# A change to a kernel

A Trainium2 kernel in raw Bass. Each change is traced through the code before it is run; then its result is given, and at the end why.

## The inputs

From the reference program:

~~~python
kernel_name = 'mk_sandwich_d1_jaxref_r4_f09347'
_drawn_inputs = setup_inputs
def setup_inputs(seed: int=0):
    np.random.seed(seed)
    _w = jnp.asarray
    def _L0_attn_setup():
        import jax, jax.numpy as jnp
        import numpy as np
        B, L, D, H = (4, 1024, 512, 16)
        HD = D // H
        EPS = 1e-09
        def phi(x):
            return jax.nn.elu(x) + 1.0
        key = jax.random.key(seed)
        k1, k2, k3 = jax.random.split(key, 3)
        x = jax.random.normal(k1, (B, L, D), dtype=jnp.float32)
        W_qkv = jax.random.normal(k2, (3 * D, D), dtype=jnp.float32) * D ** (-0.5)
        W_out = jax.random.normal(k3, (D, D), dtype=jnp.float32) * D ** (-0.5)
        return {'x': x, 'W_qkv': W_qkv, 'W_out': W_out}
    _L0_attn_in = _L0_attn_setup()
    def _L0_ffn_setup():
        import jax, jax.numpy as jnp
        import numpy as np
        GROUP_SIZE = 64
        def ternary_quant(w_fp32, g=GROUP_SIZE):
            w = w_fp32.astype(jnp.bfloat16)
            w_g = w.reshape(-1, g)
            scale = jnp.clip(jnp.mean(jnp.abs(w_g), axis=-1, keepdims=True), 1e-08, None)
            q = jnp.clip(jnp.round(w_g / scale), -1, 1)
            w_hat = (q * scale).reshape(w.shape)
            return w + jax.lax.stop_gradient(w_hat - w)
        def rms_norm(x):
            eps = jnp.finfo(x.dtype).eps.astype(jnp.float32)
            xf = x.astype(jnp.float32)
            inv = jax.lax.rsqrt(jnp.mean(xf * xf, axis=-1, keepdims=True) + eps)
            return (xf * inv).astype(x.dtype)
        key = jax.random.key(seed)
        k1, k2, k3 = jax.random.split(key, 3)
        B, S, D = (2, 512, 512)
        H = 4 * D
        x = jax.random.normal(k1, (B, S, D), dtype=jnp.float32).astype(jnp.bfloat16)
        w_gate_up = jax.random.normal(k2, (2 * H, D), dtype=jnp.float32) * 0.02
        w_proj = jax.random.normal(k3, (D, H), dtype=jnp.float32) * 0.02
        return {'x': x, 'w_gate_up': w_gate_up, 'w_proj': w_proj}
    _L0_ffn_in = _L0_ffn_setup()
    _d = {'L0_attn_x': _L0_attn_in['x'], 'L0_attn_W_qkv': _L0_attn_in['W_qkv'], 'L0_attn_W_out': _L0_attn_in['W_out'], 'L0_ffn_w_gate_up': _L0_ffn_in['w_gate_up'], 'L0_ffn_w_proj': _L0_ffn_in['w_proj']}
    _x0 = _d['L0_attn_x']
    _d['L0_attn_x'] = jax.random.normal(jax.random.fold_in(jax.random.key(seed), 1), (4, 1024, 512), dtype=_x0.dtype)
    del _x0
    return _d
def setup_inputs(seed=0):
    import zlib
    import numpy as np
    out = dict(_drawn_inputs(seed))
    spreads = {}
    factors = {}
    for name, (base, spread) in spreads.items():
        noise = np.random.default_rng([zlib.crc32(name.encode()), seed]).standard_normal(out[name].shape)
        drawn = base * np.exp(spread * noise) if base else spread * noise
        out[name] = jnp.asarray(drawn.astype(out[name].dtype))
    for name, factor in factors.items():
        out[name] = (out[name] * factor).astype(out[name].dtype)
    return out
~~~

## The kernel

This version passes the check below. Parts that the changes do not touch are left out, as marked.

~~~python
from contextlib import ExitStack
import concourse.bass as bass
from concourse import mybir
F32 = mybir.dt.float32
F32R = mybir.dt.float32r
BF16 = mybir.dt.bfloat16
FP16 = mybir.dt.float16
ALU = mybir.AluOpType
ACT = mybir.ActivationFunctionType
AX_X = mybir.AxisListType.X
P = 128
EPS_LN = 1e-5
# ... lines 13 to 21 left out
def sandwich_kernel(nc, x_in, w_qkv, w_out, w_gu, w_proj, out):
    B, L, D = x_in.shape
    FF = w_proj.shape[1]
    KD = D // P
    N = 512
    NT = N // P
    NC = B * L // N
    NG = 3 * KD
    MT = FF // P
# ... lines 31 to 37 stand in the diff
    ctx = ExitStack()
    with ctx:
        base = (nc.sbuf_base + 31) // 32 * 32
        limit = nc.sbuf_usable_end
        place = {"at": base}
        def sb(name, shape, dt, offset=None):
# ... lines 44 to 52 left out
        def sem(name):
            return ctx.enter_context(nc.semaphore(name))
# ... lines 55 to 62 left out
        acc = sb("acc", [P, N], F32)
        acc_b = sb("acc_b", [P, N], F32)
# ... lines 65 to 70 left out
        at_outt = place["at"]
# ... lines 72 to 78 left out
        tk = sb("tk", [P, 2, N], F32)
        tr = sb("tr", [P, 2, N], F32)
        ts = sb("ts", [P, 2, N], F32)
        at_ht = place["at"]
        ht = sb("ht", [P, 2, N], F32)
        at_x3t_b = place["at"]
        x3t_b = sb("x3t_b", [P, 2, KD, N], FP16)
        xnt_b = sb("xnt_b", [P, 2, KD, N], F32R, at_wproj)
# ... lines 87 to 92 stand in the diff
            return set_c if s == 2 else (tq, tk, tr, ts)
        def xnt_of(c):
            return xnt_b if c == 1 else xnt
# ... lines 96 to 106 stand in the diff
        diag = sb("diag", [P, 2, P], BF16)
        row_max = sb("row_max", [P, MT, 2], F32)
        row_bound = sb("row_bound", [P, MT], F32)
        shrink = sb("shrink", [P, MT], F32)
# ... lines 111 to 125 left out
        x3t_last = sb("x3t_last", [P, 2, KD, N], FP16, at_outt)
        raw_a = [sb(f"raw_a{j}", [P, 3, D], F32, at_wproj + 4 * j * 3 * D) for j in range(KD)]
        raw_a.append(sb("raw_out", [P, KD, D], F32, at_wproj + 4 * KD * 3 * D))
        BATCHES = [("gu", 0), ("gu", 1)]
        for i in range(MT // 2):
            BATCHES += [("gu", m) for m in (2 * i + 2, 2 * i + 3) if m < MT] + [("proj", i)]
        NBATCH = len(BATCHES)
# ... lines 133 to 139 stand in the diff
        QW = 2 * N
        QG = QW // GROUP
        RAW = 3
        PARTS = 1
        RING = 6
        raw_q = sb("raw_q", [P, RAW, N], F32)
        gsc = sb("gsc", [P, RING, QG], BF16)
        grs = sb("grs", [P, RING, QG, 2], F32)
# ... lines 148 to 152 left out
        ps = [ctx.enter_context(nc.psum_tensor(f"bank{b}", [P, N], F32)) for b in range(8)]
        setup_done = sem("setup_done")
        raw_a_in = [sem(f"raw_a_in{i}") for i in range(KD + 1)]
        raw_q_in = [sem(f"raw_q_in{i}") for i in range(RAW)]
# ... lines 157 to 175 left out
        q_out = sem("q_out")
# ... lines 177 to 184 left out
        xt_hi, xt_lo = sem("xt_hi"), sem("xt_lo")
# ... lines 186 to 200 left out
        out_done = sem("out_done")
        o_kept = sem("o_kept")
        ln2_x = sem("ln2_x")
# ... lines 204 to 206 left out
        x3t_hi, x3t_lo = sem("x3t_hi"), sem("x3t_lo")
        FF_MAIN, FF_SECOND = ({name: sem(name + which) for name in (
# ... lines 209 to 211 left out
        ss_done = sem("ss_done")
# ... lines 213 to 215 left out
        def at(per_chunk, c, i):
            return per_chunk * c + (i + 1)
# ... lines 218 to 235 left out
        def wait_group_read(eng, c, g):
            j, part = divmod(g, 3)
            if part == 2:
                eng.wait_ge(kv_done, at(KD, c, j))
            else:
                eng.wait_ge(phi_act, at(2 * KD, c, 2 * j + part))
        def weight_tiles(first, last):
            for r in range(first, last):
                bank = ps[4 + r if r < 4 else r % 4]
                if r < NG:
                    j, part = divmod(r, 3)
# ... lines 247 to 274 left out
        def _(sp):
# ... lines 276 to 281 left out
            def load_halves(first, last):
                for n in range(first, last):
                    if n >= RAW:
                        sp.wait_ge(q_wb, n - RAW + 1)
# ... lines 286 to 289 left out
                    sp.dma_start(dst, src).then_inc(raw_q_in[n % RAW], 16)
            for t in range(NT):
                sp.dma_start(xn[:, t], x_ch[0][:, t]).then_inc(x0_in[t], 16)
            for i in range(KD + 1):
                load_raw(i)
            load_halves(0, RAW)
# ... lines 296 to 312 stand in the diff
            sp.dma_start(out_ch[0], xn[:]).then_inc(stored, 16)
            sp.wait_ge(stored, 16)
            sp.dma_start(xn[:], x_ch[3]).then_inc(x_loaded, 16)
# ... lines 316 to 339 left out
        def _(pe):
            def transpose_raw(first, last):
                for r, bank, _, _, _ in weight_tiles(first, last):
# ... lines 343 to 348 left out
                    elif r >= 4:
                        pe.wait_ge(xt_hi, r - 3)
                        pe.wait_ge(xt_lo, r - 3)
# ... lines 352 to 354 left out
            def transpose_x(c, tiles=range(KD), bank=lambda k: ps[k]):
                for k in tiles:
                    for t in range(NT):
                        if k == 0:
                            pe.wait_ge(xn1_ready, at(NT, c, t))
                        last = pe.transpose(bank(k)[:, t * P:(t + 1) * P], xn[:, t, k * P:(k + 1) * P], ident_f[:])
                    last.then_inc(t1_done, 1)
            def transpose_half(b, i):
                kind, m = BATCHES[b]
                turned = ident_b[:]
# ... lines 365 to 372 stand in the diff
                    pe.wait_ge(q_diag, m + 1)
                    turned = diag[:, m % 2]
                for n in range(KD):
                    cols = slice((i * KD + n) * P, (i * KD + n + 1) * P)
                    for part, w in enumerate(PLACES[b]):
                        last = pe.matmul(ps[3][:, n * P:(n + 1) * P], w[:, cols], turned, start=(part == 0), stop=(part == 1))
                last.then_inc(q_t, 1)
            def group(s, g, start=False):
                j, part = divmod(g, 3)
# ... lines 382 to 389 left out
            def transpose_x1(f, wait_bank, tiles=range(KD), first_bank=0):
                for i, k in enumerate(tiles):
                    wait_bank(k)
                    for t in range(NT):
                        if k == 0:
                            pe.wait_ge(xn3_ready, at(NT, f, t))
                        last = pe.transpose(ps[first_bank + i][:, t * P:(t + 1) * P], xn[:, t, k * P:(k + 1) * P], ident_f[:])
                    last.then_inc(t3_done, 1)
            def gate_up_unit(bank, x, m, which):
                first_row = which * FF + m * P
                for n in range(2 * KD):
                    part, k = divmod(n, KD)
# ... lines 402 to 404 left out
            def gate_up(f, m, single=MT, x=x3t):
                q, c = ffn(f)
                for which in range(2):
                    if m == 0 and which == 0:
                        pe.wait_ge(x3t_hi, KD * (f + 1))
                        pe.wait_ge(x3t_lo, KD * (f + 1))
# ... lines 411 to 415 left out
            def unit(f, m, which):
# ... lines 417 to 421 left out
                if m == 0 and which == 0:
                    pe.wait_ge(x3t_hi, KD * (f + 1))
                    pe.wait_ge(x3t_lo, KD * (f + 1))
                if f == 0:
                    pe.wait_ge(q_out, 2 * GU_AT[m] + 1 + which)
# ... lines 427 to 438 left out
            def project(f, k, att=True):
                q, c = ffn(f)
                wait_hid(f, k)
                if f == 0:
                    pe.wait_ge(q_out, 2 * (PROJ_AT[k // 2] + 1))
                for t in range(NT):
                    if k == 0 and f == 0:
                        pe.wait_ge(x3t_hi, at(KD, 1, t))
                        pe.wait_ge(x3t_lo, at(KD, 1, t))
# ... lines 448 to 452 left out
                last.then_inc(q["pr_done"], 1)
            def project_second(k):
# ... lines 455 to 457 left out
                last.then_inc(FF_SECOND["pr_done"], 1)
            def square_sums(f):
# ... lines 460 to 463 left out
                last.then_inc(ss_done, 1)
            def square_sums_of_step(s, do):
                if do.next:
                    pe.wait_ge(xt_hi, KD * (s + 2))
                    pe.wait_ge(xt_lo, KD * (s + 2))
                elif do.early:
                    pe.wait_ge(x3t_hi, KD * (s + 1))
                    pe.wait_ge(x3t_lo, KD * (s + 1))
                square_sums(s - 1)
            def project_att(s, t, bank=None):
# ... lines 474 to 480 left out
                last.then_inc(out_done, 1)
            def close(s, do):
# ... lines 483 to 492 left out
                for t in range(NT):
                    if do.next:
                        pe.wait_ge(xt_hi, at(KD, s + 1, t))
                        pe.wait_ge(xt_lo, at(KD, s + 1, t))
# ... lines 497 to 501 left out
            def step(s, do):
                f = s - 1
                q, c = ffn(f)
                if do.att:
                    for g in range(AHEAD if s == 3 else 0, NG):
                        if g == 0:
                            pe.wait_ge(xt_hi, KD * (s + 1))
                            pe.wait_ge(xt_lo, KD * (s + 1))
                        if g < 4:
                            pe.wait_ge(fin_x, at(NT, s - 2, g))
                        elif g < 8:
                            pe.wait_ge(ln2_x, at(NT, s - 1, g - 4))
# ... lines 514 to 518 left out
                for m in range(MT):
# ... lines 520 to 535 left out
                    if do.early and m == E_T3 + 1:
                        pe.wait_ge(x3t_hi, KD * s + 2)
                        transpose_x1(s, lambda k: pe.wait_ge(x3t_lo, at(KD, s, k - 2)), (2, 3), 2)
# ... lines 539 to 551 left out
            def attention_of_first():
# ... lines 553 to 555 left out
                pe.wait_ge(xt_hi, KD)
                pe.wait_ge(xt_lo, KD)
# ... lines 558 to 574 left out
            def attention_of_second():
                pe.wait_ge(xt_hi, 2 * KD)
                pe.wait_ge(xt_lo, 2 * KD)
                for g in range(NG):
# ... lines 579 to 581 left out
                        wait_group_read(pe, 1, g - 4)
                    group(1, g, start=True)
                    if g == 6:
                        pe.wait_ge(att_hi, KD)
# ... lines 586 to 603 stand in the diff
                            wait_group_read(pe, 1, 8 + t)
                            project_att(1, t, ps[4 + t])
                pe.wait_ge(ln2_x, 2 * NT)
# ... lines 607 to 613 stand in the diff
                    if last > first:
                        transpose_half(first, 1)
                    unit(1, m - BEHIND, 0)
                    transpose_half(last, int(last == first))
# ... lines 618 to 640 stand in the diff
                pe.wait_ge(xt_lo, 3 * KD)
                for g in range(3):
                    pe.wait_ge(fin_x, at(NT, 0, g))
                    group(2, g, start=True)
# ... lines 645 to 665 left out
                pe.wait_ge(xt_hi, 4 * KD)
                pe.wait_ge(xt_lo, 4 * KD)
# ... lines 668 to 683 left out
        def _(act):
# ... lines 685 to 688 left out
            def cast(b):
                wb = PLACES[b][0]
                if b >= RING:
                    act.wait_ge(q_t, 2 * (b - RING + 1))
                elif b < 4:
                    act.wait_ge(qkv_done, NG)
                else:
                    act.wait_ge(out_done, NT)
                for i in range(2):
                    n = 2 * b + i
                    act.wait_ge(raw_q_in[n % RAW], 16 * (n // RAW + 1))
                    act.activation(wb[:, i * N:(i + 1) * N], raw_q[:, n % RAW], ACT.Copy).then_inc(q_wb, 1)
            def put_half(b, i):
# ... lines 702 to 704 left out
                if kind == "gu":
                    act.activation(half_place(b, i), src, ACT.Copy).then_inc(q_out, 1)
                else:
# ... lines 708 to 710 left out
                    act.activation(half_place(b, i), src, ACT.Copy,
                                   scale=grow[:, 2 * n + i:2 * n + i + 1]).then_inc(q_out, 1)
            def turn(b):
                kind, m = BATCHES[b]
                if kind == "gu":
                    act.wait_ge(q_shrink, m // 2 + 1)
                    if m >= 2:
                        act.wait_ge(q_t, 2 * (GU_AT[m - 2] + 1))
                    act.activation(diag[:, m % 2], unit_b[:], ACT.Copy, scale=shrink[:, m:m + 1]).then_inc(q_diag, 1)
            def turn_and_cast(b):
                if b + 2 < NBATCH:
                    turn(b + 2)
                if b + RING < NBATCH:
                    cast(b + RING)
            def split_x(c, tiles=range(KD), bank=lambda k: ps[k]):
                for k in tiles:
                    act.wait_ge(t1_done, at(KD, c, k))
                    act.activation(xnt_of(c)[:, 0, k], bank(k)[:], ACT.Copy).then_inc(xt_hi, 1)
            def features(s, j, start=False):
                tq, tk, tr, ts = sets_of(s)
                for part, (te, trl) in enumerate(((tq, tr), (tk, ts))):
                    g = 3 * j + part
                    act.wait_ge(qkv_done, at(NG, s, g))
                    if part == 0 and s == 2 and j == 0:
                        act.wait_ge(FF_MAIN["up_done"], MT)
                        act.wait_ge(FF_SECOND["up_done"], MT)
                    if part == 0 and s == 3 and j == 0:
                        act.wait_ge(out_done, 3 * NT)
# ... lines 739 to 742 left out
            def out_hi(s, j):
                act.wait_ge(att_out, at(KD, s, j))
                if s == 2:
                    act.wait_ge(FF_SECOND["pr_done"], j + 1)
                if j == 0 and s == 3:
                    act.wait_ge(FF_SECOND["pr_done"], MT)
                if j == 0 and s > 3:
                    act.wait_ge(out_done, NT * s)
                act.activation(outt_of(s, 0)[:, j], sets_of(s)[2][:, j % 2], ACT.Copy).then_inc(att_hi, 1)
            def x3_hi(f, tiles=range(KD), first_bank=0, x=x3t):
                for i, k in enumerate(tiles):
                    act.wait_ge(t3_done, at(KD, f, k))
                    act.activation(x[:, 0, k], ps[first_bank + i][:], ACT.Copy).then_inc(x3t_hi, 1)
            def hidden_gate(s, m, single=MT):
# ... lines 757 to 765 left out
                if f == 1 and m == 0:
                    act.wait_ge(out_done, 2 * NT)
                act.activation(ht_of(f)[:, m % 2], pair_bank(f, m, 0, single)[:], ACT.Silu,
                               scale=1.0 / SCALE3).then_inc(q["silu_done"], 1)
            def hidden_hi(s, m):
                f = s - 1
                q, c = ffn(f)
                act.wait_ge(q["h_done"], at(MT, c, m))
                if f == 1:
                    if m == 0:
                        act.wait_ge(att_lo, 2 * KD)
# ... lines 777 to 787 stand in the diff
                    if m >= HR:
                        act.wait_ge(q["pr_done"], at(MT, c, m - HR))
                act.activation(hid_of(f, 0, m), ht_of(f)[:, m % 2], ACT.Copy).then_inc(q["h_hi"], 1)
            def hidden_square(s, m):
                f = s - 1
                q, c = ffn(f)
                h = ht_of(f)[:, m % 2]
                act.wait_ge(q["h_lo"], at(MT, c, m))
                if m == 0 and f > 1:
                    act.wait_ge(ss_done, f)
                act.activation(acc_of(f)[:] if m == 0 else h, h, ACT.Square, scale=grow[:, m:m + 1]).then_inc(q["sq_done"], 1)
# ... lines 799 to 802 left out
            def close(s, do):
                if do.next:
                    act.wait_ge(qkv_done, NG * (s + 1))
                    for k in range(KD):
                        act.wait_ge(t1_done, at(KD, s + 1, k))
                        act.activation(xnt[:, 0, k], ps[k][:], ACT.Copy).then_inc(xt_hi, 1)
            def step(s, do):
# ... lines 810 to 813 left out
                for m in range(MT):
                    hidden(s, m, do.single)
                    if do.early and E_OUT <= m < E_OUT + NT:
                        t = m - E_OUT
                        act.wait_ge(out_done, at(NT, s, t))
                        act.activation(o_last[:, t], ps[2 + t % 2][:], ACT.Copy).then_inc(o_kept, 1)
# ... lines 820 to 822 left out
                    if m in (3, 5) and do.att:
                        out_hi(s, 1 + m // 2)
                close(s, do)
            def start():
                split_weights(0, 4)
                split_x(0)
                split_weights(4, 4 * KD)
                features(0, 0, True), features(0, 1, True), split_x(1)
                out_hi(0, 0), features(0, 2, True), out_hi(0, 1), features(0, 3, True)
# ... lines 832 to 845 stand in the diff
                    hidden_gate(1, m), put_half(first, 0)
                    if n > 0:
                        hidden_square(2, n - 1)
                    hidden_hi(1, m)
                    if last > first:
                        put_half(first, 1)
                    hidden_gate(2, n), put_half(last, int(last == first)), hidden_square(1, m), hidden_hi(2, n)
                    if last > first:
# ... lines 854 to 862 stand in the diff
                act.wait_ge(qkv_done, 3 * NG)
                split_x(3, bank=lambda k: ps[4 + k])
            start()
            run_steps(act, step)
        @block.gpsimd
        def _(pool):
            for n, (t, v) in enumerate(((ident_f, 0.0), (ident_b, 0.0), (unit_b, 0.0), (ones, 1.0), (mhalf, -0.5), (grs, GROUP * 1e-8))):
# ... lines 870 to 874 left out
            def part(a, i):
# ... lines 876 to 879 left out
            def divide(b):
                wb, yq = PLACES[b]
                pool.wait_ge(q_rec, b + 1)
                for i in range(PARTS):
                    pool.tensor_tensor(part(yq, i), part(wb, i), spread(grs[:, b % RING, :, 0], i), ALU.mult).then_inc(q_y, 1)
            def row_power(i):
# ... lines 886 to 893 left out
            def scale_back(b):
                yq = PLACES[b][1]
                pool.wait_ge(q_tern, b + 1)
                for i in range(PARTS):
                    pool.tensor_tensor(part(yq, i), part(yq, i), spread(gsc[:, b % RING], i), ALU.mult).then_inc(q_wh, 1)
            def rstd(which, c):
                q = LN[which]
                pool.wait_ge(q["var_s"], 2 * (c + 1))
                pool.tensor_tensor(q["rstd"][:], q["var"][:], mhalf[:].to_broadcast([P, NT]), ALU.pow).then_inc(q["rstd_s"], 1)
                pool.wait_ge(q["rstd_s"], c + 1)
                pool.tensor_tensor(q["nb"][:], q["nm"][:], q["rstd"][:], ALU.mult).then_inc(q["nb_s"], 1)
                pool.wait_ge(q["nb_s"], c + 1)
                own_instruction(pool)
# ... lines 907 to 911 left out
            def numden(s, j):
# ... lines 913 to 927 left out
            def power_and_divide(b):
                divide(b)
                if BATCHES[b][0] == "gu" and BATCHES[b][1] % 2 == 1:
                    row_power(BATCHES[b][1] // 2)
# ... lines 932 to 934 left out
            def finish_x1_rows(f, x1=x1):
                for t in range(NT):
                    pool.wait_ge(ln2_x, at(NT, f, t))
                    own_instruction(pool)
                    pool.tensor_scalar(x1[:, t], x1[:, t], 1.0, LN["2"]["nb"][:, t:t + 1], ALU.mult, ALU.add).then_inc(x1_ready, 1)
            def norm_x1(s, x1=x1, early=False):
# ... lines 941 to 955 left out
            def add_square(f, m):
                q, c = ffn(f)
                acc = acc_of(f)
                if m >= 1:
                    pool.wait_ge(q["sq_done"], at(MT, c, m))
                    if m > 1:
                        pool.wait_ge(q["acc_done"], (MT - 1) * c + m - 1)
                    pool.tensor_tensor(acc[:], acc[:], ht_of(f)[:, m % 2], ALU.add).then_inc(q["acc_done"], 1)
# ... lines 964 to 981 left out
            def step(s, do):
                if do.att:
                    finish_x1(s - 1), numden(s, 0), norm_x1(s), numden(s, 1), numden(s, 2), numden(s, 3)
                for m in range(MT):
                    add_square(s - 1, m)
# ... lines 987 to 989 left out
                        finish_x1(s, x1_last)
                    if do.early and m == E_NORM:
                        norm_x1(s + 1, x1=x1_last, early=True)
# ... lines 993 to 1011 stand in the diff
                    if TURNED[m][-1] > b:
                        scale_back_and_divide(b + 1)
                    if n > 0:
                        add_square(1, n - 1)
                    if m == MT - 1:
# ... lines 1017 to 1023 stand in the diff
                numden(2, 0), numden(2, 1), norm_x(3), numden(2, 2), numden(2, 3)
                close(2, Step(2))
            start()
            run_steps(pool, step)
        @block.vector
        def _(dve):
            def split_weights(first, last):
# ... lines 1031 to 1034 left out
            def scale(b):
                if b < NBATCH:
                    scale_sums(b), scale_rest(b)
# ... lines 1038 to 1042 left out
            def scale_rest(b):
# ... lines 1044 to 1047 left out
                dve.tensor_reduce(scales, grs[:, b % RING], AX_X, ALU.max).then_inc(q_scale, 1)
                dve.wait_ge(q_scale, b + 1)
                dve.reciprocal(grs[:, b % RING, :, 0], scales).then_inc(q_rec, 1)
# ... lines 1051 to 1056 left out
            def row_shrink(i):
                pair = slice(2 * i, 2 * i + 2)
                dve.wait_ge(q_grow, i + 1)
                dve.reciprocal(shrink[:, pair], grow[:, pair]).then_inc(q_shrink, 1)
            def shrink_turned(b):
                if b < NBATCH and BATCHES[b][0] == "gu" and BATCHES[b][1] % 2 == 1:
                    row_shrink(BATCHES[b][1] // 2)
            def ternary(b):
                if b >= NBATCH:
                    return
                y = PLACES[b][1][:]
                dve.wait_ge(q_y, PARTS * (b + 1))
                dve.tensor_scalar(y, y, 1.0 / GROUP, -1.0 / GROUP, ALU.min, ALU.max).then_inc(q_clip, 1)
                dve.wait_ge(q_clip, b + 1)
                dve.tensor_scalar(y, y, ROUND, ROUND, ALU.add, ALU.subtract).then_inc(q_tern, 1)
            def diff(b):
                if b >= NBATCH:
                    return
                wb, yq = PLACES[b]
                dve.wait_ge(q_wh, PARTS * (b + 1))
                dve.tensor_tensor(yq[:], yq[:], wb[:], ALU.subtract).then_inc(q_diff, 1)
            def stats(which, c, src, wait):
# ... lines 1079 to 1091 left out
                else:
                    eps = EPS_LN * (D // HEADS) if which == "2" else EPS_LN
                    scale = SCALE3 ** -2 if which == "3" else 1.0
                    dve.tensor_scalar(q["var"][:], q["mv"][:, :, 1], eps, scale, ALU.add, ALU.mult).then_inc(q["var_s"], 1)
# ... lines 1096 to 1106 left out
            def front_features(s, j):
                tq, tk, tr, ts = sets_of(s)
                d = j % 2
                dve.wait_ge(phi_act, at(2 * KD, s, 2 * j))
                dve.scalar_tensor_tensor(tq[:, d], tq[:, d], 1.0, tr[:, d], ALU.min, ALU.add).then_inc(phiq, 1)
                dve.wait_ge(phi_act, at(2 * KD, s, 2 * j + 1))
                dve.scalar_tensor_tensor(tk[:, d], tk[:, d], 1.0, ts[:, d], ALU.min, ALU.add).then_inc(phik, 1)
            def front_products(s, j, start=False):
                tq, tk, tr, ts = sets_of(s)
                d = j % 2
                dve.wait_ge(qkv_done, at(NG, s, 3 * j + 2))
                dve.wait_ge(phiq, at(KD, s, j))
                dve.wait_ge(phik, at(KD, s, j))
                dve.tensor_tensor(tr[:, d], tk[:, d], qkv_bank(start, 3 * j + 2)[:], ALU.mult).then_inc(kv_done, 1)
            def front_sums(s, j, odd):
# ... lines 1122 to 1133 left out
                dve.tensor_copy(carry[:, 1, j:j + 1], ts[:, d, N - 1:N]).then_inc(carry_done, 1)
                dve.wait_ge(kvc_done, at(KD, s, j))
                dve.tensor_copy(carry[:, 0, j:j + 1], tr[:, d, N - 1:N]).then_inc(carry_done, 1)
            def back_reciprocal(s, j):
                tq, tk, tr, ts = sets_of(s)
                d = j % 2
                dve.wait_ge(den_ready, at(KD, s, j))
                dve.reciprocal(tk[:, d], tk[:, d]).then_inc(rec_done, 1)
            def back_output(s, j):
                tq, tk, tr, ts = sets_of(s)
                d = j % 2
                dve.wait_ge(num_ready, at(KD, s, j))
                dve.wait_ge(rec_done, at(KD, s, j))
                dve.wait_ge(carry_done, 2 * KD * s + 2 * (j + 1))
                dve.tensor_tensor(tr[:, d], tq[:, d], tk[:, d], ALU.mult).then_inc(att_out, 1)
            def back_lo(s, j):
                tq, tk, tr, ts = sets_of(s)
                d = j % 2
                dve.wait_ge(att_hi, at(KD, s, j))
                if s == 2:
                    dve.wait_ge(FF_SECOND["pr_done"], KD + j + 1)
                dve.tensor_tensor(outt_of(s, 1)[:, j], tr[:, d], outt_of(s, 0).bitcast(F32)[:, j], ALU.subtract).then_inc(att_lo, 1)
            def back_split(s, j):
                back_output(s, j)
                back_lo(s, j)
            def stats_att(s, first_bank=0):
                stats("2", s, lambda t: ps[first_bank + t][:], lambda t: dve.wait_ge(out_done, at(NT, s, t)))
            def add_ln2(f, x1=x1, o=lambda t: ps[t][:]):
                dve.wait_ge(xres_loaded, 16 * (f + 1))
                dve.wait_ge(LN["2"]["rstd_s"], f + 1)
                for t in range(NT):
                    dve.scalar_tensor_tensor(x1[:, t], o(t), LN["2"]["rstd"][:, t:t + 1], x1[:, t],
                                             ALU.mult, ALU.add).then_inc(ln2_x, 1)
            def stats_x1(f, x1=x1):
                stats("3", f, lambda t: x1[:, t], lambda t: dve.wait_ge(x1_ready, at(NT, f, t)))
            def x3_lo(f, tiles=range(KD), first_bank=0, x=x3t):
                for i, k in enumerate(tiles):
                    dve.wait_ge(x3t_hi, at(KD, f, k))
                    dve.tensor_tensor(x[:, 1, k], ps[first_bank + i][:], x[:, 0, k], ALU.subtract).then_inc(x3t_lo, 1)
# ... lines 1173 to 1175 left out
            def hidden_value(f, m, single=MT):
                q, c = ffn(f)
                h = ht_of(f)[:, m % 2]
                dve.wait_ge(q["silu_done"], at(MT, c, m))
                dve.wait_ge(q["up_done"], at(MT, c, m))
                dve.tensor_tensor(h, h, pair_bank(f, m, 1, single)[:], ALU.mult).then_inc(q["h_done"], 1)
            def hidden_lo(f, m):
                q, c = ffn(f)
                dve.wait_ge(q["h_hi"], at(MT, c, m))
                dve.tensor_tensor(hid_of(f, 1, m), ht_of(f)[:, m % 2], hid_of(f, 0, m), ALU.subtract).then_inc(q["h_lo"], 1)
            def split_x(c, tiles=range(KD), bank=lambda k: ps[k]):
                x = xnt_of(c)
                for k in tiles:
                    dve.wait_ge(xt_hi, at(KD, c, k))
                    dve.tensor_tensor(x[:, 1, k], bank(k)[:], x[:].bitcast(F32)[:, 0, k], ALU.subtract).then_inc(xt_lo, 1)
            def read_square_sums(f):
                dve.wait_ge(ss_done, f + 1)
# ... lines 1193 to 1199 left out
            def close(s, do):
# ... lines 1201 to 1204 left out
                def before_tile(t):
# ... lines 1206 to 1209 left out
                    elif t == 0:
                        dve.wait_ge(q["pr_done"], MT * (c + 1))
# ... lines 1212 to 1243 left out
            def tile(s, j):
                d = (s, j + 1) if j < KD - 1 else (s + 1, 0)
                back_reciprocal(s, j)
                front_features(*d), front_products(*d, True)
                back_output(s, j)
                front_sums(*d, d[0] % 2 == 1)
                back_lo(s, j)
            def start():
                stats_x(0)
                split_weights(0, 4)
                split_x(0)
# ... lines 1255 to 1280 stand in the diff
                    shrink_turned(b + 3), scale(b + 4), hidden_value(1, n)
                    if TURNED[m][-1] > b:
                        diff(b + 2)
                    hidden_lo(1, n)
                    if TURNED[m][-1] > b:
                        ternary(b + 3), shrink_turned(b + 4), scale(b + 5)
                    if m == MT - 2:
                        stats_x(2)
                def before_first(t):
                    if t == 0:
                        dve.wait_ge(FF_MAIN["pr_done"], MT)
# ... lines 1292 to 1304 stand in the diff
                back_reciprocal(2, 3), back_output(2, 3), back_lo(2, 3)
                split_x(3, bank=lambda k: ps[4 + k])
                stats("f", 1, lambda t: ps[t][:], before_second)
# ... lines 1308 to 1332 left out
~~~

## The check

Each version is built for the chip and then run in the instruction-level simulator with its race detector on. The run must end, and the outputs must be finite and agree with the reference within bounds. A version can fail by a data race, a semaphore race, a deadlock, NaN or inf, wrong values, a read of memory that it has not written, or a refusal by the build. The simulator fills memory that was never written with NaN and refuses most reads of bytes that still belong to an earlier tile.

## Change 1, to the kernel above

~~~diff
--- before.py
+++ after.py
@@ -31,7 +31,8 @@
     HR = KD
     LAG = 3
     AHEAD = 3
-    BEHIND = 4
+    BEHIND = 6
+    EARLY = 3
     assert L == 2 * N and KD == 4 and NT == 4 and MT == 16
     x_ch = x_in.rearrange("b l d -> (b l) d").rearrange("(c t p) d -> c p t d", t=NT, p=P)
     out_ch = out.rearrange("b l d -> (b l) d").rearrange("(c t p) d -> c p t d", t=NT, p=P)
@@ -87,6 +88,8 @@
         outt_b = sb("outt_b", [P, 2, KD, N], F32R, at_wproj + 2 * MT * D)
         x1_b = sb("x1_b", [P, NT, D], F32, at_sets + 4 * NT * D)
         hid_b = [sb(f"hid_b{m}", [P, 2, N], FP16, (at_sets if m < MT // 2 else at_outt) + 4 * N * (m % (MT // 2))) for m in range(MT)]
+        hid_early = [sb(f"hid_early{m}", [P, 2, N], FP16, at_outt + 4 * N * m) for m in range(EARLY)]
+        acc_early = sb("acc_early", [P, N], F32, at_outt + 4 * N * EARLY)
         outt_c = sb("outt_c", [P, 2, KD, N], F32R, at_sets)
         set_c = [sb(f"set_c{i}", [P, 2, N], F32, (at_x3t, at_x3t_b)[i // 2] + 8 * N * (i % 2)) for i in range(4)]
         def sets_of(s):
@@ -96,11 +99,13 @@
         def outt_of(c, part):
             return {1: outt_b, 2: outt_c}.get(c, outt)[:, part]
         def hid_of(f, part, m):
+            if f == 0 and m < EARLY:
+                return hid_early[m][:, part]
             return hid_b[m][:, part] if f == 1 else hid[:, part, m % HR]
         def ht_of(f):
             return ht_b if f == 1 else ht
         def acc_of(f):
-            return acc_b if f == 1 else acc
+            return {0: acc_early, 1: acc_b}.get(f, acc)
         ident_f = sb("ident_f", [P, P], F32)
         ident_b = sb("ident_b", [P, P], BF16)
         unit_b = sb("unit_b", [P, P], BF16)
@@ -133,7 +138,7 @@
         GU_AT = {m: BATCHES.index(("gu", m)) for m in range(MT)}
         PROJ_AT = {i: BATCHES.index(("proj", i)) for i in range(MT // 2)}
         TURNED = {0: [2], 1: [3], 2: [4], 3: [5]}
-        for m in range(BEHIND, MT):
+        for m in range(4, MT):
             n = TURNED[m - 1][-1] + 1
             TURNED[m] = [n, n + 1] if m % 2 == 0 else [n]
         assert TURNED[MT - 1] == [NBATCH - 1]
@@ -296,17 +301,17 @@
             sp.wait_ge(t1_done, KD)
             sp.dma_start(xn[:], x_ch[1]).then_inc(x_loaded, 16)
             sp.dma_start(x1[:], x_ch[0]).then_inc(xres_loaded, 16)
-            load_halves(RAW, 15)
+            load_halves(RAW, 20)
             sp.wait_ge(att_hi, 2 * KD)
             sp.wait_ge(att_lo, 2 * KD)
             sp.dma_start(x1_b[:], x_ch[1]).then_inc(xres_loaded, 16)
-            load_halves(15, 22)
+            load_halves(20, 26)
             sp.wait_ge(x1_ready, 2 * NT)
             sp.dma_start(out_ch[1], x1_b[:]).then_inc(kept_x1, 16)
-            load_halves(22, 26)
+            load_halves(26, 30)
             sp.wait_ge(t3_done, 2 * KD)
             sp.dma_start(xn[:], x_ch[2]).then_inc(x_loaded, 16)
-            load_halves(26, 2 * NBATCH)
+            load_halves(30, 2 * NBATCH)
             sp.wait_ge(y_ready, NT)
             sp.wait_ge(kept_x1, 16)
             sp.dma_start(x1[:], out_ch[1]).then_inc(back_x1, 16)
@@ -365,8 +370,7 @@
                 if i == 0:
                     pe.wait_ge(q_diff, b + 1)
                 if b == 0 and i == 0:
-                    pe.wait_ge(x3t_hi, KD)
-                    pe.wait_ge(x3t_lo, KD)
+                    pe.wait_ge(ln2_x, NT)
                 else:
                     pe.wait_ge(q_out, 2 * b + i)
                 if kind == "gu" and i == 1:
@@ -586,18 +590,21 @@
                         pe.wait_ge(att_lo, KD)
                         for t in range(NT):
                             project_att(0, t)
-                pe.wait_ge(ln2_x, NT)
-                transpose_x1(0, lambda k: None)
             def feed_forward_of_both():
-                for b in (0, 1):
-                    for i in range(2):
-                        transpose_half(b, i)
+                def wait_first_batch(k):
+                    if k == KD - 1:
+                        pe.wait_ge(q_out, 2)
+                transpose_half(0, 0), transpose_half(0, 1)
+                transpose_x1(0, wait_first_batch)
                 for m in range(BEHIND):
+                    first, last = TURNED[m][0], TURNED[m][-1]
                     unit(0, m, 0)
-                    transpose_half(TURNED[m][0], 0)
+                    transpose_half(first if m > 0 else 1, 0)
                     unit(0, m, 1)
-                    transpose_half(TURNED[m][0], 1)
-                    if m == 0:
+                    transpose_half(first if m > 0 else 1, 1)
+                    if m == 0 or last > first:
+                        transpose_half(last, 0), transpose_half(last, 1)
+                    if m == EARLY - 1:
                         pe.wait_ge(att_hi, 2 * KD)
                         pe.wait_ge(att_lo, 2 * KD)
                         for t in range(NT):
@@ -607,7 +614,8 @@
                 transpose_x1(1, lambda k: None, first_bank=4)
                 for m in range(BEHIND, MT):
                     first, last = TURNED[m][0], TURNED[m][-1]
-                    project(0, m - BEHIND)
+                    for k in range(EARLY) if m == BEHIND else (m - 4,):
+                        project(0, k)
                     unit(0, m, 0)
                     transpose_half(first, 0)
                     unit(0, m, 1)
@@ -618,23 +626,24 @@
                     unit(1, m - BEHIND, 1)
                     if last > first:
                         transpose_half(last, 1)
-                for m in range(MT, MT + BEHIND):
-                    k = m - MT
-                    unit(1, m - BEHIND, 0)
-                    if k < 2:
-                        project(0, MT - BEHIND + 2 * k), project(0, MT - BEHIND + 2 * k + 1)
-                    if k == 0:
+                for i in range(BEHIND):
+                    n = MT - BEHIND + i
+                    unit(1, n, 0)
+                    if i < 2:
+                        project(0, MT - 4 + 2 * i), project(0, MT - 3 + 2 * i)
+                    if i == 0:
                         pe.wait_ge(q_out, 2 * NBATCH)
-                    else:
-                        pe.wait_ge(xt_hi, at(KD, 2, k - 1))
-                        pe.wait_ge(xt_lo, at(KD, 2, k - 1))
-                    if k == 2:
+                    elif i < KD:
+                        pe.wait_ge(xt_hi, at(KD, 2, i - 1))
+                        pe.wait_ge(xt_lo, at(KD, 2, i - 1))
+                    if i == 2:
                         pe.wait_ge(ss_read, 1)
-                    transpose_x(2, (k,), lambda k: ps[3])
-                    unit(1, m - BEHIND, 1)
-                    if k == 1:
-                        pe.wait_ge(xt_hi, at(KD, 2, k))
-                        pe.wait_ge(xt_lo, at(KD, 2, k))
+                    if i < KD:
+                        transpose_x(2, (i,), lambda k: ps[3])
+                    unit(1, n, 1)
+                    if i == 1:
+                        pe.wait_ge(xt_hi, at(KD, 2, i))
+                        pe.wait_ge(xt_lo, at(KD, 2, i))
                         square_sums(0)
             def attention_of_third():
                 pe.wait_ge(xt_hi, 3 * KD)
@@ -777,11 +786,15 @@
                     if m == MT // 4:
                         act.wait_ge(kept_x1, 16)
                     if m == MT // 2:
-                        act.wait_ge(out_done, NT)
+                        act.wait_ge(FF_MAIN["pr_done"], EARLY)
+                    if m == MT // 2 + EARLY:
+                        act.wait_ge(ss_done, 1)
                     if m == 3 * MT // 4:
                         act.wait_ge(q_t, 2 * NBATCH)
                 else:
                     if f == 0 and m == 0:
+                        act.wait_ge(out_done, NT)
+                    if f == 0 and m == EARLY:
                         act.wait_ge(out_done, 2 * NT)
                     if m == 0:
                         act.wait_ge(q["pr_done"], MT * c)
@@ -832,14 +845,20 @@
                 cast(0), cast(1), out_hi(0, 2), features(1, 0, True)
                 cast(2), out_hi(0, 3), features(1, 1, True)
                 cast(3), out_hi(1, 0), features(1, 2, True)
-                cast(4), out_hi(1, 1), features(1, 3, True)
-                cast(5), turn(0), turn(1), out_hi(1, 2), x3_hi(0)
-                put_half(0, 0), put_half(0, 1), turn_and_cast(0), out_hi(1, 3)
-                put_half(1, 0), put_half(1, 1), turn_and_cast(1)
-                for m in range(BEHIND):
-                    b = TURNED[m][0]
-                    hidden_gate(1, m), put_half(b, 0), hidden_hi(1, m), put_half(b, 1)
-                    turn_and_cast(b), hidden_square(1, m)
+                cast(4), turn(0), turn(1), put_half(0, 0), put_half(0, 1), cast(5)
+                x3_hi(0), out_hi(1, 1), hidden_gate(1, 0), features(1, 3, True)
+                put_half(1, 0), hidden_hi(1, 0), put_half(1, 1), turn(2), turn(3), cast(6), cast(7)
+                put_half(2, 0), put_half(2, 1), cast(8), hidden_square(1, 0), out_hi(1, 2)
+                for m in range(1, BEHIND):
+                    hidden_gate(1, m)
+                    for n, b in enumerate(TURNED[m]):
+                        put_half(b, 0)
+                        if n == 0:
+                            hidden_hi(1, m)
+                        put_half(b, 1), cast(b + RING)
+                    hidden_square(1, m), turn(TURNED[m][-1] + 1)
+                    if m == EARLY - 1:
+                        out_hi(1, 3)
                 x3_hi(1, first_bank=4, x=x3t_b)
                 for m in range(BEHIND, MT):
                     first, last, n = TURNED[m][0], TURNED[m][-1], m - BEHIND
@@ -854,9 +873,12 @@
                         put_half(last, 1)
                     for b in TURNED[m]:
                         turn_and_cast(b)
-                for m in range(MT, MT + BEHIND):
-                    n = m - BEHIND
-                    hidden_gate(2, n), hidden_square(2, n - 1), split_x(2, (m - MT,), lambda k: ps[3]), hidden_hi(2, n)
+                for i in range(BEHIND):
+                    n = MT - BEHIND + i
+                    hidden_gate(2, n), hidden_square(2, n - 1)
+                    if i < KD:
+                        split_x(2, (i,), lambda k: ps[3])
+                    hidden_hi(2, n)
                 hidden_square(2, MT - 1)
                 features(2, 0, True), features(2, 1, True), out_hi(2, 0), features(2, 2, True)
                 out_hi(2, 1), features(2, 3, True), out_hi(2, 2), out_hi(2, 3)
@@ -993,19 +1015,22 @@
                 close(s, do)
             def start():
                 norm_x(0), numden(0, 0), norm_x(1), numden(0, 1), numden(0, 2), numden(0, 3)
-                numden(1, 0), divide(0), numden(1, 1), rstd("2", 0), finish_x1_rows(0)
-                divide(1), row_power(0), scale_back(0), norm_x1(1), numden(1, 2), divide(2), scale_back(1)
-                numden(1, 3), divide(3), row_power(1), scale_back(2), divide(4), scale_back(3), divide(5)
+                numden(1, 0), divide(0), scale_back(0), numden(1, 1), divide(1), row_power(0)
+                rstd("2", 0), finish_x1_rows(0), norm_x1(1), scale_back(1), divide(2)
+                numden(1, 2), scale_back(2), divide(3), row_power(1)
                 for m in range(BEHIND):
-                    b = TURNED[m][0]
-                    scale_back(b + 2)
+                    if m == BEHIND - 2:
+                        finish_x1_rows(1, x1_b)
+                    if m == BEHIND - 1:
+                        norm_x1(2, x1_b)
+                    for b in TURNED[m]:
+                        scale_back(b + 1), power_and_divide(b + 3)
+                    add_square(0, m)
                     if m == 0:
+                        numden(1, 3)
+                    if m == BEHIND - 3:
                         rstd("2", 1)
-                    if m == 1:
-                        finish_x1_rows(1, x1_b)
-                    if m == 2:
-                        norm_x1(2, x1_b)
-                    power_and_divide(b + 4), add_square(0, m)
+                scale_back(TURNED[BEHIND][0] + 1), power_and_divide(TURNED[BEHIND][0] + 2), power_and_divide(TURNED[BEHIND][0] + 3)
                 for m in range(BEHIND, MT):
                     b, n = TURNED[m][0], m - BEHIND
                     scale_back_and_divide(b), add_square(0, m)
@@ -1017,7 +1042,7 @@
                         norm_x(2)
                 for m in range(MT - BEHIND, MT):
                     add_square(1, m - 1)
-                    if m == MT - 3:
+                    if m == MT - BEHIND + 1:
                         rstd("f", 0)
                 add_square(1, MT - 1)
                 close(1, Step(1))
@@ -1255,26 +1280,34 @@
                 split_weights(4, 4 * KD)
                 front(0, 0, False, True), stats_x(1)
                 tile(0, 0), split_x(1), tile(0, 1), tile(0, 2), tile(0, 3)
-                scale(0), tile(1, 0), scale(1)
+                scale(0), tile(1, 0), ternary(0), scale(1)
                 stats_att(0)
-                back_reciprocal(1, 1), front_features(1, 2), front_products(1, 2, True), ternary(0)
-                back_output(1, 1), front_sums(1, 2, True)
-                add_ln2(0), back_lo(1, 1), row_shrink(0)
-                stats_x1(0)
-                scale(2), tile(1, 2), ternary(1), diff(0), scale(3)
-                back_reciprocal(1, 3), x3_lo(0), back_output(1, 3), row_shrink(1), ternary(2), back_lo(1, 3)
-                diff(1), scale(4), ternary(3), diff(2), scale(5)
-                for m in range(BEHIND):
+                back_reciprocal(1, 1), row_shrink(0)
+                add_ln2(0), stats_x1(0)
+                diff(0), ternary(1), scale(2)
+                front_features(1, 2), front_products(1, 2, True), x3_lo(0), diff(1)
+                back_output(1, 1), front_sums(1, 2, True), back_lo(1, 1), scale(3), ternary(2)
+                diff(2), hidden_value(0, 0), back_reciprocal(1, 2), row_shrink(1), ternary(3), hidden_lo(0, 0), scale(4)
+                front_features(1, 3), front_products(1, 3, True), back_output(1, 2), front_sums(1, 3, True), back_lo(1, 2)
+                for m in range(1, BEHIND):
                     b = TURNED[m][0]
-                    hidden_value(0, m), diff(b + 1), hidden_lo(0, m), ternary(b + 2)
-                    if m == 0:
+                    if m == BEHIND - 1:
+                        stats_x1(1, x1_b)
+                    shrink_turned(b + 1), diff(b), ternary(b + 1), hidden_value(0, m)
+                    if m == 1:
+                        back_reciprocal(1, 3)
+                    if TURNED[m][-1] > b:
+                        scale(b + 3), diff(b + 1), ternary(b + 2)
+                    hidden_lo(0, m), scale(TURNED[m][-1] + 3)
+                    if m == 1:
+                        back_split(1, 3)
+                    if m == BEHIND - 3:
                         stats_att(1, 4)
-                    if m == 1:
+                    if m == BEHIND - 2:
                         add_ln2(1, x1_b, lambda t: ps[4 + t][:])
-                    if m == 2:
-                        stats_x1(1, x1_b)
-                    shrink_turned(b + 3), scale(b + 4)
+                b = TURNED[BEHIND][0]
                 x3_lo(1, first_bank=4, x=x3t_b)
+                diff(b), ternary(b + 1), scale(b + 2), scale(b + 3)
                 for m in range(BEHIND, MT):
                     n, b = m - BEHIND, TURNED[m][0]
                     hidden_value(0, m), diff(b + 1), hidden_lo(0, m), ternary(b + 2)
@@ -1292,13 +1325,16 @@
                 def before_second(t):
                     if t == 0:
                         dve.wait_ge(FF_SECOND["pr_done"], MT)
-                for m in range(MT, MT + BEHIND):
-                    n = m - BEHIND
-                    hidden_value(1, n), split_x(2, (m - MT,), lambda k: ps[3]), hidden_lo(1, n)
-                    if m == MT + 1:
+                for i in range(BEHIND):
+                    n = MT - BEHIND + i
+                    hidden_value(1, n)
+                    if i < KD:
+                        split_x(2, (i,), lambda k: ps[3])
+                    hidden_lo(1, n)
+                    if i == 1:
                         read_square_sums(0)
                         stats("f", 0, lambda t: ps[4 + t][:], before_first)
-                    if m == MT + 2:
+                    if i == 2:
                         add_final(0)
                 front_features(2, 0), read_square_sums(1), front_products(2, 0, True), front_sums(2, 0, False)
                 tile(2, 0), stats_x(3), tile(2, 1), tile(2, 2)
~~~

### Trace

1. Hunks in diff order.
 - Constants: BEHIND 4 to 6, new EARLY = 3.
 - SBUF: `hid_early0..2` and `acc_early` placed over `at_outt`.
 - `hid_of` and `acc_of` pick these for f = 0.
 - TURNED: the start of its loop becomes the literal 4.
 - SP: `load_halves` cuts move from 15/22/26 to 20/26/30, around the waits on `att_hi`, `x1_ready` and `t3_done`.
 - PE: `transpose_half(0, 0)` waits on `ln2_x` instead of `x3t_hi/lo`; `transpose_x1(0)` moves into the feed-forward, with a `q_out` wait for bank 3; project_att(1) moves to m = 2; projects 0..2 come together at m = 6; the tail loop is rewritten.
 - ACT: `hidden_hi` waits change; the start sequence is reordered, with casts, put_halves and `out_hi(1, ...)` interleaved.
 - Pool: start reordered, `rstd("f", 0)` moved.
 - DVE: start and tail reordered.

2. Sizes of the overlays. `outt` part 0 holds KD*N*4 = 8192 bytes per partition. `hid_early` m takes 2*512*2 = 2048 bytes at 2048*m, so bytes 0 to 6143; `acc_early` takes 6144 to 8191. Is chunk 0's `outt` still being read at the first write? `hidden_hi` for f = 0, m = 0 has `act.wait_ge(out_done, NT)`, and project_att(0) is what raises that. The square into `acc_early` follows on the same engine and waits for `h_lo`. Ordered.

3. Later owners of the bytes. `hid_b` 8..10 lie on `hid_early` 0..2, and `hid_b` 11 lies on `acc_early`. At m = 8 ACT waits `FF_MAIN["pr_done"]` >= 3, so the three early projects have read. At m = 11 it waits `ss_done` >= 1. Can that wait be met? The tail trip i = 1 has n = 11: PE does unit(1, 11, ...), projects 14 and 15, transpose_x(2, (1,)), then square_sums(0). ACT does hidden_gate(2, 11), hidden_square(2, 10), split_x(2, (1,)), and only then hidden_hi(2, 11). PE needs `xt_hi` and `xt_lo` at k = 1, which come from split_x before the blocked line. No circle in the printed lines; the bodies of unit and square_sums are left out.

4. PSUM bank 3. `transpose_half(0, 0)` writes ps[3], which held project_att(0, 3); `pe.wait_ge(ln2_x, NT)` follows the DVE's last read of it in add_ln2(0). transpose_x1(0) reuses ps[3] at k = 3 after `pe.wait_ge(q_out, 2)`, when both put_halves of batch 0 have read it. The next transpose_half(1, 0) stands after unit(0, 0, 0), which waits `x3t_hi` and `x3t_lo` at KD, so x3_hi and x3_lo have finished with the bank. Closed.

5. Batches and halves. BATCHES is gu0, gu1, gu2, gu3, proj0, gu4, gu5, proj1 and on; NBATCH = 24. TURNED stays 0:[2], 1:[3], 2:[4], 3:[5], 4:[6, 7], 5:[8]. PE's m = 0 trip turns batch 1, then batch 2 through `if m == 0 or last > first`. ACT likewise puts 0, 1 and 2 before the loop, with cast(6), cast(7), cast(8). The order agrees.

6. Does the SP feed enough halves to ACT? SP does:
 - `load_halves(RAW, 20)`, which issues halves 3 to 19;
 - `sp.wait_ge(att_hi, 2 * KD)`, value 8;
 - `sp.wait_ge(att_lo, 2 * KD)`;
 - the x1_b load;
 - `load_halves(20, 26)`.

 Half 20 is therefore issued only after `att_hi` reaches 8. `att_hi` is raised once by each `out_hi`; the first four are chunk 0's, and the eighth is out_hi(1, 3).

7. Where is out_hi(1, 3) on ACT? out_hi(1, 0) stands on the cast(3) line, out_hi(1, 1) and out_hi(1, 2) before the loop. out_hi(1, 3) is under `if m == EARLY - 1`, at the end of trip m = 2. The trips by hand:
 - before the loop: casts 0 to 8, halves 0 to 17;
 - m = 1, b = 3: `put_half(b, 1), cast(b + RING)` gives cast(9), halves 18 and 19, both loaded; half 19 needs q_wb >= 17, met by the first half of cast(8);
 - m = 2, b = 4: cast(10), halves 20 and 21, then hidden_square(1, 2), turn(5), out_hi(1, 3).

8. What does cast(10) wait for? With n = 20 the line `act.wait_ge(raw_q_in[n % RAW], 16 * (n // RAW + 1))` is raw_q_in[2] >= 112. The loads on that semaphore are halves 2, 5, 8, 11, 14, 17 and 20, at 16 each. Up to half 19 there are six, so it stands at 96. The seventh is half 20, which SP issues only after `att_hi` >= 8. ACT executes in order, so out_hi(1, 3) cannot pass the blocked cast. ACT waits on SP and SP waits on ACT.

9. Can another path raise either side? `raw_q_in` is incremented in the printed code only by load_halves, and the halves from 20 on are in `load_halves(20, 26)` and the calls after it. `att_hi` comes only from out_hi; no other printed `att_hi` increment exists. The old version had only casts 0 to 6 before out_hi(1, 3), halves 0 to 13, against a limit of 15, so the same scheme closed there; here 22 halves are demanded against 20. Nothing depends on timing.

10. Who else stops? PE at m = 2 waits `att_hi` 8 before project_att(1), so it halts too. DVE halts in back_split(1, 3) at m = 1, whose back_lo waits att_hi at(KD, 1, 3) = 8. These hang on ACT and offer no way out.

11. Could a race be reported before the stop? Up to ACT trip m = 2 the newly moved accesses are the early hidden buffers (step 2), bank 3 (step 4) and the diag pair. turn(2) rewrites diag slot 0 after `q_t` >= 2, and turn(3) rewrites slot 1 after `q_t` >= 4, so both follow the transposes that read them. Cast(6) to cast(8) wait q_t 2, 4 and 6, so those rings are free. The unit banks against ps[4..7] still in use by attention rest on pair_bank and unit lines that are left out.

12. Does the start get as far as trip m = 2? DVE's ternary(0) follows tile(1, 0), and Pool's scale_back(0) follows divide(0). numden(1, 1) follows front(1, 1) inside tile(1, 0), and row_power(0) precedes row_shrink(0), which feeds turn(0). No earlier circle shows; one would in any case give the same kind of failure.

13. Weighing. The circle of steps 6 to 8 is certain on every schedule: ACT stops in cast(10) at raw_q_in[2] = 96 of 112, while SP waits for att_hi at 7 of 8. A race beforehand is possible only in unprinted bank choices. The forecast is a hang.

Verdict before the run: it deadlocks (chance of passing: 3 in 100).

### Result

The version deadlocked.

~~~text
DeadlockException: Deadlock detected!
simulate(): machine quiescent with 10 timeline(s) still parked — deadlock:
  Core 0: PL waits for DVE, DVE waits for PL.
  Core 0: PL is stuck at I-8579 (TensorTensor, kernel.py:906): q_rec (Sem131) is 5 and must be >= 6. DVE I-10103 (Reciprocal, kernel.py:1075) would add 1, but comes 8 instructions after I-10088, where DVE is stuck; 18 more instructions would add to it.
  Core 0: DVE is stuck at I-10088 (TensorScalarPtr, kernel.py:1094): q_y (Sem132) is 4 and must be >= 5. PL I-8579 (TensorTensor, kernel.py:906) would add 1, but PL is stuck at it; 19 more instructions would add to it.
  Core 0: SP is stuck at I-196 (EventSemaphore, just before kernel.py:307): att_hi (Sem174) is 7 and must be >= 8. ACT I-6914 (Activation, kernel.py:760) would add 1, but comes 19 instructions after I-6881, where ACT is stuck; 24 more instructions would add to it.
  Core 0: PE is stuck at I-977 (EventSemaphore, just before kernel.py:382): q_diff (Sem136) is 4 and must be >= 5. DVE I-10114 (TensorTensor, kernel.py:1102) would add 1, but comes 14 instructions after I-10088, where DVE is stuck; 19 more instructions would add to it.
  Core 0: ACT is stuck at I-6881 (Activation,
~~~

## Trying a fix

Pool stands in divide(5), `q_rec` 5 of 6; DVE in ternary(4), `q_y` 4 of 5. Start divides 0 to 3, then `power_and_divide(b + 3)` begins at 5: batch 4 is skipped and 11 comes twice. DVE likewise scales 0 to 4, then 6, with 11 twice. Both offsets must be 2. Three more circles follow. `out_hi(1, 3)` closes ACT trip 2, behind work needing DVE trip 2, while DVE waits in trip 1; it also demands halves 20 and 21. Pool's trip-4 `finish_x1_rows` precedes `scale_back(7)`, needed before DVE's trip-4 `add_ln2`. `hidden_hi` at m = 4 awaits a project PE issues at m = 6; for f = 0 slots recur only from HR + EARLY. ACT's line is cut in the message.

~~~diff
--- before.py
+++ after.py
@@ -799,5 +799,5 @@
                     if m == 0:
                         act.wait_ge(q["pr_done"], MT * c)
-                    if m >= HR:
+                    if m >= HR + (EARLY if f == 0 else 0):
                         act.wait_ge(q["pr_done"], at(MT, c, m - HR))
                 act.activation(hid_of(f, 0, m), ht_of(f)[:, m % 2], ACT.Copy).then_inc(q["h_hi"], 1)
@@ -858,5 +858,5 @@
                         put_half(b, 1), cast(b + RING)
                     hidden_square(1, m), turn(TURNED[m][-1] + 1)
-                    if m == EARLY - 1:
+                    if m == 1:
                         out_hi(1, 3)
                 x3_hi(1, first_bank=4, x=x3t_b)
@@ -1025,5 +1025,5 @@
                         norm_x1(2, x1_b)
                     for b in TURNED[m]:
-                        scale_back(b + 1), power_and_divide(b + 3)
+                        scale_back(b + 1), power_and_divide(b + 2)
                     add_square(0, m)
                     if m == 0:
@@ -1298,11 +1298,10 @@
                         back_reciprocal(1, 3)
                     if TURNED[m][-1] > b:
-                        scale(b + 3), diff(b + 1), ternary(b + 2)
-                    hidden_lo(0, m), scale(TURNED[m][-1] + 3)
+                        scale(b + 2), diff(b + 1), ternary(b + 2)
+                    hidden_lo(0, m), scale(TURNED[m][-1] + 2)
                     if m == 1:
                         back_split(1, 3)
                     if m == BEHIND - 3:
                         stats_att(1, 4)
-                    if m == BEHIND - 2:
                         add_ln2(1, x1_b, lambda t: ps[4 + t][:])
                 b = TURNED[BEHIND][0]
~~~

Pool now divides 4 to 10 in the loop, then 11 and 12; DVE scales 5 to 10, then the same pair. `out_hi(1, 3)` follows cast(9), so 20 halves suffice. `add_ln2` at trip 3 needs only Pool's `rstd` of that trip, and x1_ready then releases half 26. For f = 0, slot 3 is first reused at m = 7, after four projects. The remaining risk is in left-out lines: the banks of `unit`, the waits of `hidden_gate`, and the buffers in PLACES. Chance of passing: 66 in 100.

The patched version passed the check.

The pass confirms the renumbered series together with the moved lines; the patched version was not run on a chip. It cures the fault and keeps the deeper lead. `out_hi(1, 3)` and add_ln2(1) each come one trip earlier, and for f = 0 the hid wait starts at m = 7. No run tested those three changes alone. "needs only Pool's `rstd`" is false: `add_ln2` also waits `xres_loaded` >= 32.

## Why change 1 failed

A look-ahead series must start where the prologue ends. Before the change Pool's prologue ended with `divide(5)` and the first trip issued batch 6 through `power_and_divide(b + 4)`; DVE's `scale(5)` and `scale(b + 4)` met in the same way.

The rule comes from the code and the message: an engine with an in-order queue cannot pass its own unmet wait. The waits are real semaphores and no remaining increment can run, so a chip would hang as well.

The trace in hindsight. The forecast of a deadlock was reached by a wrong cause. The message's pair is Pool and DVE, which step 12 dismissed with "No earlier circle shows".

Steps 8 and 13, "ACT stops in cast(10)", are false: PE has not yet transposed batch 4. ACT stops a trip earlier, most likely at hidden_hi(1, 1): it waits `h_done` >= 2, and hidden_value(0, 1) stands on DVE after the blocked ternary(4). This is read from the code. Step 10's "DVE halts in back_split(1, 3)" is false: DVE stops earlier in that trip. PE likewise stops before its wait on `att_hi` for project_att(1). Its "These hang on ACT" is false too: PE lacks `q_diff` and DVE lacks `q_y`, and neither comes from ACT.

The counts of steps 6 to 8, `raw_q_in` 96 of 112 against `att_hi` 7 of 8, recount correctly but describe a circle that the run did not reach; the patched version lacks it. Step 3 missed hidden_hi(1, 4) waiting `pr_done` >= 1 with project(0, 0) moved to m = 6. Step 11 leaned on left-out lines.

To carry over. When a software pipeline's prologue and look-ahead offsets change, list the batch numbers each engine issues through prologue, loop and epilogue, and check that every batch occurs exactly once and that none is issued behind a wait that itself needs that batch.
